# A change to a kernel

A Trainium2 kernel in raw Bass. Each change is traced through the code before it is run; then its result is given, and at the end why.

## The inputs

From the reference program:

~~~python
kernel_name = 'mk_flamingo_gated_d4_seqx_r4_e1ae16'
~~~

The reference program's inputs, by name, type and shape:

~~~text
x: float32 [8, 256, 256]
ctx_1024: float32 [8, 77, 256]
mask_BxS2_bf1: bool [8, 77]
g_xattn: float32 [4]
g_ffn: float32 [4]
L0_xattn_fm_w: float32 [16, 16]
L0_xattn_fm_b: float32 [16]
L0_xattn_fc_w: float32 [256, 512]
L0_xattn_fc_b: float32 [256]
L0_ffn_weight: float32 [256, 256]
L1_xattn_Wq: float32 [256, 256]
L1_xattn_bq: float32 [256]
L1_xattn_Wk: float32 [256, 256]
L1_xattn_bk: float32 [256]
L1_xattn_Wv: float32 [256, 256]
L1_xattn_bv: float32 [256]
L1_ffn_W1: float32 [1024, 256]
L1_ffn_b1: float32 [1024]
L1_ffn_W2: float32 [256, 1024]
L1_ffn_b2: float32 [256]
L2_xattn_wq_w: float32 [256, 256]
L2_xattn_wq_b: float32 [256]
L2_xattn_wk_w: float32 [256, 256]
L2_xattn_wk_b: float32 [256]
L2_xattn_wv_w: float32 [256, 256]
L2_xattn_wv_b: float32 [256]
L2_xattn_wo_w: float32 [256, 256]
L2_xattn_wo_b: float32 [256]
L2_ffn_router_w: float32 [8, 256]
L2_ffn_w1: float32 [8, 256, 1024]
L2_ffn_w2: float32 [8, 1024, 256]
L3_xattn_W1: float32 [256, 256]
L3_xattn_b1: float32 [256]
L3_xattn_W2: float32 [256, 256]
L3_xattn_b2: float32 [256]
L3_xattn_gamma: float32 [256]
L3_xattn_beta: float32 [256]
L3_ffn_weights: float32 [256, 256]
L3_ffn_scale: float32 [256]
L3_ffn_bias: float32 [256]
~~~

## The kernel

This version passes the check below. Parts that the changes do not touch are left out, as marked.

~~~python
B, S, D = 8, 256, 256
P = 128
CH = D // P
TT = B * S // P
TB = S // P
KEYS = 77
NK = B * KEYS
HALF = NK // 2
HEADS = 16
HG = 4
GR = HEADS // HG
GK = HG * KEYS
FF = 4 * D
E = 8
# ... lines 15 to 17 left out
MT = B * S * 2 // P + E - 1
PAIRS = B // 2
# ... lines 20 to 24 left out
def build(nc, a, out, phases=8):
# ... lines 26 to 34 left out
    with ctx:
        def sb(name, shape, dt=f32):
            return ctx.enter_context(nc.sbuf_tensor(name, shape, dt))
        def sem(name):
            return ctx.enter_context(nc.semaphore(name))
        seeds = []
        def counted(name):
            s = sem(name)
            seeds.append(s)
            return Share(s, 0)
# ... lines 45 to 47 left out
            def past(self, n):
                return n + (self.base + 1)
# ... lines 50 to 73 left out
        def apart(eng):
            eng.sem_inc(s_apart, 1)
        x = sb("x", [P, TT, D])
        xkeep = sb("xkeep", [P, TT, D])
        experts = sb("experts", [P, 2 * E * CH * FF])
        EW = CH * FF
        EARLY = 5
        arena_at = [EARLY * EW]
        def arena(n, parts=P):
            at = arena_at[0]
            arena_at[0] += n
            assert arena_at[0] <= 2 * E * EW
            return experts[0:parts, at:at + n]
# ... lines 87 to 96 left out
        tern1 = arena(EW // 2).bitcast(bf16).rearrange("p (c n) -> p c n", c=CH)
        tern2 = arena(EW // 2).bitcast(bf16).rearrange("p (c n) -> p c n", c=FF // P)
# ... lines 99 to 103 left out
        top = [arena(TB * HG * PADDED) for _ in range(2)]
# ... lines 105 to 107 left out
        b1bc = arena(FF)
# ... lines 109 to 112 left out
        vtmp = experts[:, kb_at:kb_at + EW]
        hmag = [xkeep[:, 4 * u:4 * u + 4, :].rearrange("p t d -> p (t d)") for u in range(2)]
        kb0, kb1 = (k[:, :, :].rearrange("p g n -> p (g n)") for k in kb)
        xq = [k[:, 0:S].bitcast(bf16).rearrange("p (t d) -> p t d", t=TB) for k in (kb0, kb1)]
        hq = [k[:, S:S + FF // 2].bitcast(bf16) for k in (kb0, kb1)]
        stage1 = xkeep[:, 0:8, :].rearrange("p t d -> p (t d)")
        stage2 = xkeep[:, 8:16, :].rearrange("p t d -> p (t d)")
        ident = sb("ident", [P, P])
        identb = sb("identb", [P, P], bf16)
        ones = sb("ones", [P, P])
        ctxT = sb("ctxT", [P, CH, NK])
        ctxn = sb("ctxn", [KEYS, B, D])
# ... lines 125 to 131 stand in the diff
        rows = arena(2 * D, KEYS).rearrange("p (k n) -> p k n", k=2)
        cols = sb("cols", [P, 16])
        gates = sb("gates", [P, 2 * 4])
        graw = sb("graw", [P, 2 * 4])
        st = [sb(f"st{i}", [P, TB, 6]) for i in range(2)]
        mv = [sb(f"mv{i}", [P, TB, 2]) for i in range(2)]
# ... lines 138 to 156 left out
        w3a, w3b, w3f = (xkeep[:, 2 * k:2 * k + 2, :] for k in range(3))
        bc3 = xkeep[:, 6:10, :]
        b2row, gamg, betg = (xkeep[:, 13 + k, :] for k in range(3))
        def rows7(k):
            at = EARLY * EW + 2 * k * TB * D
            return [experts[:, at + p * TB * D:at + (p + 1) * TB * D].rearrange("p (t d) -> p t d", t=TB)
                    for p in range(2)]
        xl, xa, xb, ya, xbT = (rows7(k) for k in range(5))
        rwT = sb("rwT", [P, CH, E])
        lg = [sb(f"lg{i}", [P, TB, E]) for i in range(2)]
        ix = [sb(f"ix{i}", [P, TB, 8], u32) for i in range(2)]
        topv = sb("topv", [P, TT, 2])
        topi = sb("topi", [P, TT, 2])
        lower = sb("lower", [P, P])
        iota = sb("iota", [P, P + 4 * TT + MT])
        rown = sb("rown", [P, MT], i32)
        dest = sb("dest", [P, MT], i32)
        gate2 = sb("gate2", [P, TT, 2])
# ... lines 175 to 182 stand in the diff
        xe = [v.rearrange("p (t d) -> p t d", t=TB) for v in post[0:2]]
        xeT = post[2].rearrange("p (c s) -> p c s", c=CH)
        ye = post[3].rearrange("p (t d) -> p t d", t=TB)
# ... lines 186 to 192 stand in the diff
        ps = [ctx.enter_context(nc.psum_tensor(f"ps{i}", [P, 2, 512], f32)) for i in range(4)]
        def bank(i):
            return ps[i // 2][:, i % 2, :]
        xs_d = nc.dram_tensor("expert_in", [TT * P, D], f32).ap()
        yt_d = nc.dram_tensor("token_out", [3 * B * S + MT * P, D], f32).ap()
        L = (0, 1, 2, 3, 4)
# ... lines 199 to 203 left out
        s_w = {n: sem(f"s_w{n}") for n in (0, 1, 2, 3, 4, 5, 7)}
        s_we = sem("s_we")
# ... lines 206 to 265 left out
        rt_v = counted("rt_v")
        rt_a = counted("rt_a")
        rt_p = counted("rt_p")
        routed = counted("routed")
# ... lines 270 to 274 left out
        inv_s = counted("inv_s")
        s_ld = [sem(f"s_ld{u}") for u in range(3)]
        s_st = [sem(f"s_st{u}") for u in range(3)]
        s_y = [sem(f"s_y{u}") for u in range(4)]
        own_v = Tally(sem("own_v"))
        own_p = Tally(sem("own_p"))
# ... lines 281 to 289 stand in the diff
        r7 = sem("r7")
        n7 = sem("n7")
        t7 = sem("t7")
        k7 = sem("k7")
        sc7 = sem("sc7")
        sb7 = sem("sb7")
# ... lines 296 to 321 left out
        g7 = sem("g7")
        w8p = sem("w8p")
        inv_d = sem("inv_d")
# ... lines 325 to 330 left out
        def least(n):
            return max(n, 0) if isinstance(n, int) else n
        def bit_steps(eng, step):
            for k in range(-4, 3):
                step(0, k)
            with eng.Fori(0, 2) as r:
# ... lines 337 to 340 left out
        def ahead_steps(eng, step):
            step(-1, False, True)
            with eng.Fori(0, PAIRS - 1) as q:
# ... lines 344 to 356 left out
        def late(n):
            return E * EW + n * EW
        N4 = SC
        val2 = vall[:, 0:B * HEADS * 32].rearrange("p (b h e) -> p b h e", b=B, h=HEADS)
        pair2 = vall[:, 0:B * HEADS * 32].rearrange("p (b c s h e) -> p b c s h e", b=B, c=CH, s=2, h=HG)
# ... lines 362 to 366 left out
        def _(sp):
            xv = a["x"].rearrange("b (t p) d -> p (b t) d", p=P)
            sp.dma_start(ident[:, :], a["ident"]).then_inc(s_ctx, 16)
            sp.dma_start(ctxn[:, :, :], a["ctx"].rearrange("b k d -> k b d")).then_inc(s_ctx, 16)
            for dst, key in ((lower, "lower"), (iota, "iota"), (hsel, "hsel"), (cols, "cols")):
                sp.dma_start(dst[:, :], a[key]).then_inc(s_cst, 16)
# ... lines 373 to 375 left out
            sp.dma_start(fmw[:, :, :], a["fmw"]).then_inc(s_w[0], 16)
            sp.dma_start(gb[:, :, :], a["outb"].partition_broadcast(P)).then_inc(s_w[0], 16)
            sp.dma_start(x[:, :, :], xv).then_inc(s_x, 16)
            sp.dma_start(fcw[:, :, :], a["fcw"].rearrange("(c p) n -> p c n", p=P)).then_inc(s_w[0], 16)
            sp.dma_start(sgw[:, :, :], a["sgw"].rearrange("(c p) n -> p c n", p=P)).then_inc(s_w[1], 16)
            for w, key in ((w1q, "w1q"), (w1k, "w1k"), (w1v, "w1v")):
                sp.dma_start(w[:, :, :], a[key].rearrange("(c p) n -> p c n", p=P)).then_inc(s_w[2], 16)
            sp.dma_start(stage1.rearrange("p (c n) -> p c n", c=CH), a["bw1"].rearrange("(c p) n -> p c n", p=P)).then_inc(s_w[3], 16)
            sp.dma_start(b1bc, a["bb1"].partition_broadcast(P)).then_inc(s_w[3], 16)
            sp.dma_start(b2bc, a["bb2"].partition_broadcast(P)).then_inc(s_w[3], 16)
            for w, key in ((w2q, "w2q"), (w2k, "w2k"), (w2v, "w2v")):
                sp.dma_start(w[:, :, :], a[key].rearrange("(c p) n -> p c n", p=P)).then_inc(s_w[4], 16)
            sp.dma_start(w2o[:, :, :], a["w2o"].rearrange("(c p) n -> p c n", p=P)).then_inc(s_w[4], 16)
            sp.dma_start(mrow8[:, :], a["mask"].partition_broadcast(P)).then_inc(s_w[4], 16)
            sp.dma_start(rwT[:, :, :], a["rw"].rearrange("(c p) n -> p c n", p=P)).then_inc(s_w[5], 16)
            sp.wait_ge(s_seeded, 1)
            if phases >= 3:
                sp.wait_ge(done[0].sem, done[0].past(TT))
                sp.dma_start(stage2.rearrange("p (c n) -> p c n", c=FF // P),
                             a["bw2"].rearrange("(c p) n -> p c n", p=P)).then_inc(s_w[3], 16)
            if phases >= 6:
                def first(e):
                    sp.dma_start(experts[:, e * EW:(e + 1) * EW].rearrange("p (c n) -> p c n", c=CH),
                                 a["ew1"][e].rearrange("(c p) n -> p c n", p=P)).then_inc(s_we, 16)
                def second(e):
                    sp.dma_start(experts[:, late(e):late(e) + EW].rearrange("p (c n) -> p c n", c=FF // P),
                                 a["ew2"][e].rearrange("(c p) n -> p c n", p=P)).then_inc(s_we, 16)
# ... lines 403 to 414 left out
                for w, key in ((w3a, "w3a"), (w3b, "w3b"), (w3f, "w3f")):
                    sp.dma_start(w, a[key].rearrange("(c p) n -> p c n", p=P)).then_inc(s_w[7], 16)
                sp.dma_start(bc3, a["bc3"].partition_broadcast(P)).then_inc(s_w[7], 16)
                sp.dma_start(xkeep[:, 13:14, :], a["b2"].partition_broadcast(P)).then_inc(s_w[7], 16)
                for u in range(3):
                    sp.wait_ge(s_st[u], MT // 3 * 16)
# ... lines 421 to 431 left out
        def _(gp):
# ... lines 433 to 444 left out
            def heads_keys(n, bb, batches=(0, 1)):
                for p in batches:
# ... lines 447 to 449 left out
                    dst = kb[p].rearrange("p g (h k) -> p g h k", h=HG)
                    src = kall[:, :, bass.ds(b * KEYS, KEYS)].unsqueeze(2).broadcast_to([P, GR, HG, KEYS])
                    sel = hsel[:, 0:4].unsqueeze(1).unsqueeze(3).broadcast_to([P, GR, HG, KEYS])
                    nc.gpsimd.tensor_tensor(dst, src, sel, ALU.mult).then_inc(kb_s[n].sem, 1)
# ... lines 454 to 528 left out
            if phases >= 4:
# ... lines 530 to 544 left out
                def top_mask(i):
# ... lines 546 to 548 left out
                    nc.gpsimd.tensor_tensor(dv, dv, mrow[:, b * KEYS:(b + 1) * KEYS].unsqueeze(1)
                                            .broadcast_to([P, TB * HG, KEYS]), ALU.add).then_inc(mk_s, 1)
# ... lines 551 to 604 left out
            if phases >= 6:
                gp.wait_ge(inv_h, 1)
                nc.gpsimd.tensor_tensor(spots[:, :, 1, :], here, iota[:, P + 2 * TT:P + 4 * TT].unsqueeze(2)
                                        .broadcast_to([P, 2 * TT, MT]), ALU.mult).then_inc(inv_q, 1)
# ... lines 609 to 611 left out
                for j in range(MT + 6):
                    if j < MT:
                        gp.wait_ge(m_xp.sem, m_xp.past(max(j - 2, 0)))
                        gp.indirect_dma_start(xsb[j % 3], None, xs_d,
                                              bass.IndirectOffsetOnAxis(ap=rown[:, j:j + 1], axis=0)
                                              ).then_inc(s_ld[j % 3], 16)
                    if j == 6:
                        gp.wait_ge(inv_d, 1)
                    if j >= 6:
                        u = (j - 6) % 3
                        gp.wait_ge(m_ys.sem, m_ys.past(j - 5))
                        gp.indirect_dma_start(yt_d, bass.IndirectOffsetOnAxis(ap=dest[:, j - 6:j - 5], axis=0),
                                              ysb[u], None).then_inc(s_st[u], 16)
# ... lines 625 to 637 left out
            def post_beta(b):
                two = x[:, TB * b:TB * b + TB, :]
                if b == 0:
                    gp.wait_ge(g7, 2)
                gp.wait_ge(n7, b + 1)
                nc.gpsimd.tensor_tensor(two, two, betg.unsqueeze(1).broadcast_to([P, TB, D]), ALU.add).then_inc(bet7, 1)
# ... lines 644 to 655 left out
        def _(ac):
# ... lines 657 to 659 left out
            def copy(dst, src):
                return nc.scalar.activation(dst, src, ACT.Copy)
            def turned(n, bb, used, per):
                for p in range(2):
                    ac.wait_ge(xtp[n].sem, xtp[n].past(2 * bb + p + 1))
                    ac.wait_ge(used.sem, used.past(per * bb))
                    copy(xnT[p][:, :, :].rearrange("p c s -> p (c s)"), bank(p)).then_inc(xts[n].sem, 1)
            ac.wait_ge(s_cst, 7 * 16)
            nc.scalar.activation(gates[:, :], graw[:, :], ACT.Tanh).then_inc(s_gate.sem, 1)
            for c in range(CH):
                for h in range(2):
                    ac.wait_ge(s_ctp.sem, s_ctp.past(2 * c + h + 1))
                    copy(ctxT[:, c, h * HALF:(h + 1) * HALF], bank(2 * c + h)[:, 0:HALF]).then_inc(s_cta.sem, 1)
# ... lines 673 to 677 left out
            def queries(bb):
                for p in range(2):
                    ac.wait_ge(q_p[0].sem, q_p[0].past(2 * bb + p + 1))
                    nc.scalar.activation(wk[p][:, :, :].rearrange("p (u g) s -> p u (g s)", u=2),
                                         ps[1 - p][:, :, :], ACT.Exp, bias=cols[:, 0:1]).then_inc(q_s[0].sem, 1)
            def heads(n):
                def step(bb, s, ahead):
# ... lines 685 to 700 left out
                    if live(i, ahead):
# ... lines 702 to 705 left out
                        copy(oT[i % 2][:, j // 2, :], bank(6 + i % 2)[:, 0:S]).then_inc(ot_s[n].sem, 1)
# ... lines 707 to 710 left out
            def single(n, bb):
# ... lines 712 to 715 left out
                for p in range(2):
                    ac.wait_ge(pt_p[n].sem, pt_p[n].past(2 * bb + p + 1))
                    ac.wait_ge(pv_p[n].sem, pv_p[n].past(2 * bb))
                    copy(pt[p][:, 0:S], bank(6 + p)[0:KEYS, 0:S]).then_inc(pt_s[n].sem, 1)
# ... lines 720 to 740 left out
            if phases >= 3:
# ... lines 742 to 746 left out
                def bit_step(r, k):
                    t, b, p = 4 * r + k, 2 * r + (k + 1) // 2, (k + 1) // 2 % 2
                    if k % 2 and (k + 1) // 2 < B and k >= -1:
                        ac.wait_ge(xtp[3].sem, xtp[3].past(b + 1))
                        ac.wait_ge(h_p.sem, h_p.past(least(2 * b - 2)))
                        copy(xnT[p][:, 0, :].bitcast(bf16), bank(4)[:, 0:S].bitcast(bf16)).then_inc(xts[3].sem, 1)
# ... lines 753 to 769 left out
            if phases >= 4:
# ... lines 771 to 778 left out
                def top_turned(q):
                    for p in range(2):
# ... lines 781 to 783 left out
                        copy(xnT[p][:, :, :].rearrange("p c s -> p (c s)"), bank(4 + p)).then_inc(xts[4].sem, 1)
                def top_queries(q, p):
                    ac.wait_ge(q_p[4].sem, q_p[4].past(2 * q + p + 1))
                    for m in range(CH):
                        nc.scalar.activation(wk[p][:, CH * (q % 2) + m, :], bank(4 + p)[:, m * S:(m + 1) * S], ACT.Identity,
                                             bias=cols[:, 12 + m:13 + m], scale=-0.25).then_inc(q_s[4].sem, 1)
                def top_scores(i):
# ... lines 791 to 794 left out
                    nc.scalar.activation(topv8[u][:, :, 0:KEYS].rearrange("p (t h) k -> p t h k", t=TB),
                                         ps[u][:, :, 0:GK].rearrange("p t (h k) -> p t h k", h=HG),
# ... lines 797 to 813 left out
                def top_turned_probs(i):
# ... lines 815 to 817 left out
                    nc.scalar.activation(pt[i % 2][:, :].rearrange("p (u n) -> p u n", u=2), ps[2][0:KEYS, :, :],
                                         ACT.Copy).then_inc(pt_s[4].sem, 1)
                def top_out(i):
# ... lines 821 to 824 left out
                    copy(oT[u][:, CH * (q % 2) + j // 4, :], bank(6 + u)[:, 0:S]).then_inc(oc_s, 1)
# ... lines 826 to 852 left out
            if phases >= 5:
                ac.wait_ge(done[4].sem, done[4].past(TT))
                def step5(q, own, ahead):
                    if ahead:
                        for p in range(2):
                            ac.wait_ge(nrm[5].sem, nrm[5].past(2 * q + 2 + p + 1))
                            copy(xkeep[:, bass.ds(4 * q + 4 + 2 * p, 2), :], xn[p][:, :, :]).then_inc(keep_s.sem, 1)
                        turned(5, q + 1, lg_p, 2)
                ahead_steps(ac, step5)
                ac.wait_ge(rt_v.sem, rt_v.past(2))
                nc.scalar.activation(gate2[:, :, 1], gate2[:, :, 0], ACT.Exp).then_inc(rt_a.sem, 1)
            if phases >= 6:
# ... lines 865 to 891 stand in the diff
                                               scale=scale[:, t, :])
                return ins
            def post_relu(b):
                p = b % 2
                ac.wait_ge(w17, b + 1)
                if b >= 2:
                    ac.wait_ge(w27, b - 1)
                for m in range(CH):
                    ins = nc.scalar.activation(wk[p][:, m, :], bank(4)[:, m * S:(m + 1) * S], ACT.Relu,
                                               bias=cols[:, 9 + m:10 + m])
                ins.then_inc(re7, 1)
            def post_norm8(b):
# ... lines 904 to 911 left out
                copy(xeT.rearrange("p c s -> p (c s)"), bank(6)).then_inc(k8, 1)
            def post_norm7(b):
# ... lines 914 to 922 left out
                copy(xnT[p][:, :, :].rearrange("p c s -> p (c s)"), bank(0)).then_inc(k7, 1)
# ... lines 924 to 935 left out
            def post_turned(b):
# ... lines 937 to 940 left out
                copy(xbT[p].rearrange("p c s -> p (c s)"), bank(3)).then_inc(ke7, 1)
            def post_probs(b):
# ... lines 943 to 946 left out
                copy(pt[p][:, 0:S], bank(1)[0:KEYS, S:2 * S]).then_inc(pt7, 1)
# ... lines 948 to 965 left out
        def _(ve):
# ... lines 967 to 992 left out
            ve.wait_ge(s_w[0], 3 * 16)
            ve.wait_ge(s_ctx, 2 * 16)
            nc.vector.tensor_copy(identb[:, :], ident[:, :]).then_inc(s_set.sem, 1)
# ... lines 996 to 1046 left out
            if phases >= 1:
                ve.wait_ge(s_w[1], 16)
# ... lines 1049 to 1064 left out
            def single_soft(n, bb, p):
# ... lines 1066 to 1070 left out
                nc.vector.tensor_tensor(pr[p][:, :, 0:KEYS], sv, mx[p][:, 0:TB].unsqueeze(2)
                                        .broadcast_to([P, TB, KEYS]), ALU.subtract).then_inc(sc_r[n].sem, 1)
# ... lines 1073 to 1078 left out
            if phases >= 2:
                ve.wait_ge(done[1].sem, done[1].past(TT))
                if phases >= 3:
                    ve.wait_ge(s_w[3], 4 * 16)
# ... lines 1083 to 1101 left out
                for j in range(4):
                    ve.wait_ge(prep_p[2].sem, prep_p[2].past(4 + j + 1))
                    nc.vector.tensor_tensor(vall[:, j * 512:(j + 1) * 512].rearrange("p (h d) -> p h d", h=2),
                                            bank(4 + j)[0:KEYS, :].rearrange("p (h d) -> p h d", h=2),
                                            rows[:, 0:1, :].broadcast_to([KEYS, 2, D]), ALU.add).then_inc(prep_v[2].sem, 1)
# ... lines 1107 to 1202 left out
            if phases >= 4:
# ... lines 1204 to 1217 left out
                def drop_least(i):
# ... lines 1219 to 1229 left out
                    for half in range(2):
                        ve.wait_ge(tk_r.sem, tk_r.past(base + half + 1))
# ... lines 1232 to 1234 left out
                    for half in range(2):
                        ve.wait_ge(tk_r.sem, tk_r.past(base + half + 3))
# ... lines 1237 to 1239 left out
                    for half in range(2):
                        ve.wait_ge(tk_r.sem, tk_r.past(base + half + 5))
# ... lines 1242 to 1244 left out
                def top_residual(q, m, k):
# ... lines 1246 to 1251 left out
                    nc.vector.scalar_tensor_tensor(row, src, gates[:, 2:3], row, ALU.mult, ALU.add).then_inc(done[4].sem, 1)
                top_stats(0)
                ve.wait_ge(s_w[4], 5 * 16)
# ... lines 1255 to 1272 left out
            if phases >= 5:
                ve.wait_ge(done[4].sem, done[4].past(TT))
                def step5(q, own, ahead):
# ... lines 1276 to 1289 left out
                    for p in range(2):
                        for t in range(TB):
                            ve.wait_ge(rt_m.sem, rt_m.past(4 * q + 2 * p + t + 1))
                            apart(ve)
                            nc.vector.max_index(ix[p][:, t, :], m8[p][:, t, :], lg[p][:, t, :]).then_inc(rt_i.sem, 1)
                    for p in range(2):
                        ve.wait_ge(rt_i.sem, rt_i.past(4 * q + 2 * p + 2))
                        nc.vector.tensor_copy(topv[:, bass.ds(4 * q + 2 * p, 2), :], m8[p][:, 0:2, 0:2]).then_inc(rt_c.sem, 1)
                        nc.vector.tensor_copy(topi[:, bass.ds(4 * q + 2 * p, 2), :], ix[p][:, :, 0:2]).then_inc(rt_c.sem, 1)
# ... lines 1299 to 1301 left out
                oh3 = oh.rearrange("p (q e) -> p q e", e=E)
                c5.link(nc.vector.tensor_tensor(oh3, iota[:, 0:E].unsqueeze(1).broadcast_to([P, 2 * TT, E]),
                                                topi[:, :, :].rearrange("p t k -> p (t k)").unsqueeze(2)
                                                .broadcast_to([P, 2 * TT, E]), ALU.is_equal))
                c5.link(nc.vector.tensor_tensor(gate2[:, :, 0], topv[:, :, 1], topv[:, :, 0], ALU.subtract))
                lead, own = 8 * 16, slice(8 * 16, 24 * 16)
                til, til2, til3, end = small[:, 0:12], small[:, 12:24], small[:, 24:36], small[:, 36:44]
                off, raw = small[:, 48:64], small[:, 64:80]
                where, tl, rr, pos = (small[:, 96 + 32 * k:128 + 32 * k] for k in range(4))
                one = small[:, 224:240]
                c5.step(nc.vector.memset(sum0[:, 0:lead], 0.0))
                c5.step(nc.vector.memset(sum1[:, 0:lead], 0.0))
                c5.step(nc.vector.memset(small[:, 0:36], 0.0))
                ve.wait_ge(rt_p.sem, rt_p.past(1))
                c5.link(nc.vector.tensor_copy(sum0[:, own], bank(1)[:, 0:256]))
                for k in range(4):
                    src, dst = (sum0, sum1) if k % 2 == 0 else (sum1, sum0)
                    far = 16 << k
                    c5.link(nc.vector.tensor_tensor(dst[:, own], src[:, own], src[:, lead - far:24 * 16 - far], ALU.add))
# ... lines 1321 to 1334 left out
                c5.link(nc.vector.tensor_tensor(cumo.rearrange("p (t n) -> p t n", t=TT),
                                                cum.rearrange("p (t n) -> p t n", t=TT),
                                                off.unsqueeze(1).broadcast_to([P, TT, 16]), ALU.add))
                c5.link(nc.vector.tensor_tensor(hit, cumo, oh, ALU.mult))
                c5.link(nc.vector.tensor_reduce(where, hit.rearrange("p (q e) -> p q e", e=E), AX.X, ALU.add))
# ... lines 1340 to 1343 left out
                nc.vector.tensor_tensor(here, iota[:, 0:MT].unsqueeze(1).broadcast_to([P, 2 * TT, MT]),
                                        rr.unsqueeze(2).broadcast_to([P, 2 * TT, MT]), ALU.is_equal).then_inc(inv_h, 1)
                ve.wait_ge(inv_h, 1)
                c5.link(nc.vector.tensor_scalar(spots[:, :, 0, :], here, iota[:, P:P + 1], None, ALU.mult))
                def places(k):
                    if k >= 2:
                        ve.wait_ge(inv_p.sem, inv_p.past(k - 1))
                    nc.vector.tensor_tensor(onehot[k % 2],
                                            iota[:, 0:P].unsqueeze(1).broadcast_to([P, 8, P]),
                                            tl[:, 8 * k:8 * k + 8].unsqueeze(2).broadcast_to([P, 8, P]), ALU.is_equal
# ... lines 1354 to 1357 left out
                vt, v1, v2, v3, v4 = (ptall[:, k * MT:(k + 1) * MT] for k in range(5))
                c5.link(nc.vector.tensor_copy(vt, bank(2)[:, MT:2 * MT]))
                c5.link(nc.vector.scalar_tensor_tensor(v1, vt, float(P), bank(2)[:, 0:MT], ALU.mult, ALU.add))
                c5.step(nc.vector.tensor_scalar(v2, vt, 15.5, -2048.0, ALU.is_ge, ALU.mult))
                c5.link(nc.vector.tensor_scalar(v3, vt, 31.5, -2048.0, ALU.is_ge, ALU.mult))
                c5.link(nc.vector.tensor_tensor(v4, v2, v1, ALU.add))
                nc.vector.tensor_tensor(rown[:, :], v4, v3, ALU.add).then_inc(inv_s.sem, 1)
                past = ptall[:, 5 * MT:5 * MT + 7 * MT].rearrange("p (n e) -> p n e", e=E - 1)
                ef = here.rearrange("p q j -> p (q j)").bitcast(f32)[:, 0:MT]
                c5.link(nc.vector.tensor_tensor(past, iota[:, 0:MT].unsqueeze(2).broadcast_to([P, MT, E - 1]),
                                                end[:, 0:E - 1].unsqueeze(1).broadcast_to([P, MT, E - 1]), ALU.is_ge))
# ... lines 1369 to 1397 stand in the diff
            c5.link(nc.vector.tensor_scalar(one, gate2[:, :, 1], 1.0, None, ALU.add))
            c5.link(nc.vector.reciprocal(gate2[:, :, 0], one))
            c5.link(nc.vector.tensor_tensor(cum2, gate2[:, :, 1], gate2[:, :, 0], ALU.mult))
            c5.link(nc.vector.tensor_copy(gate2[:, :, 1], cum2))
# ... lines 1402 to 1415 stand in the diff
                if b >= 2:
                    ve.wait_ge(taken, b - 1)
                for t in range(TB):
                    ve.wait_ge(own_v.sem, at[t])
                    ins = nc.vector.bn_aggr(means[p][:, t, :], stats[p][:, t, :])
# ... lines 1421 to 1433 left out
            def post_soft(b):
# ... lines 1435 to 1441 left out
                nc.vector.tensor_tensor(pr[p][:, :, 0:KEYS], sv, mx[p][:, 0:TB].unsqueeze(2)
                                        .broadcast_to([P, TB, KEYS]), ALU.subtract).then_inc(sb7, 1)
# ... lines 1444 to 1461 left out
            def post_scaled(b):
                p = b % 2
                ve.wait_ge(za7, b + 1)
                n = own_v.mark(nc.vector.tensor_tensor(xa[p], xa[p], bc3[:, 0:1, :].broadcast_to([P, TB, D]), ALU.mult))
# ... lines 1466 to 1468 left out
                nc.vector.tensor_tensor(xb[p], xa[p], bc3[:, 1:2, :].broadcast_to([P, TB, D]), ALU.add).then_inc(xb7, 1)
# ... lines 1470 to 1476 left out
            def post_gated(b):
# ... lines 1478 to 1480 left out
                n = own_v.mark(nc.vector.tensor_tensor(ya[p], ya[p], gamg.unsqueeze(1).broadcast_to([P, TB, D]),
# ... lines 1482 to 1487 left out
            def post_out(b):
# ... lines 1489 to 1493 left out
                nc.vector.scalar_tensor_tensor(two, ye, gates[:, 7:8], two, ALU.mult, ALU.add).then_inc(d8, 1)
# ... lines 1495 to 1512 left out
        def _(pe):
# ... lines 1514 to 1613 left out
            pe.wait_ge(s_w[0], 3 * 16)
# ... lines 1615 to 1642 left out
            def values(n, wval):
                for b in range(B):
                    dst = bank(4 + b // 2)[0:KEYS, (b % 2) * D:(b % 2 + 1) * D]
# ... lines 1646 to 1650 left out
            if phases >= 2:
                pe.wait_ge(done[1].sem, done[1].past(TT))
                pe.wait_ge(s_w[2], 3 * 16)
# ... lines 1654 to 1699 left out
            if phases >= 3:
                pe.wait_ge(done[2].sem, done[2].past(TT))
                pe.wait_ge(prep_v[3].sem, prep_v[3].past(16))
                pe.wait_ge(s_w[4], 5 * 16)
                keys(4, w2k)
                def values_out(b):
                    dst = bank(5 + b % 3)[0:KEYS, 0:D]
# ... lines 1707 to 1714 left out
                def bit_step(r, k):
                    t = 4 * r + k
                    first = isinstance(r, int) and r == 0
# ... lines 1718 to 1763 left out
            if phases >= 4:
# ... lines 1765 to 1794 left out
                def top_probs(i):
# ... lines 1796 to 1802 left out
                    for h in range(HG):
                        for t in range(TB):
                            at = (h % 2) * S + t * P
                            ins = nc.tensor.transpose(ps[2][0:KEYS, h // 2, at:at + P],
                                                      pr[i % 2][:, t, h * KEYS:(h + 1) * KEYS], ident[:, :])
                    ins.then_inc(pt_p[4].sem, 1)
                def top_values(i):
# ... lines 1810 to 1814 left out
                    for h in range(HG):
                        ins = nc.tensor.matmul(bank(6 + u)[32 * h:32 * h + 32, 0:S], val2[:, 2 * q + u, j // 2 * HG + h, :],
                                               pt[u][:, h * S:(h + 1) * S], start=s2 == 0, stop=s2 == 1)
                    ins.then_inc(pv_p[4].sem, 1)
                def top_final(q, m, k):
# ... lines 1820 to 1824 left out
                    for h in range(CH):
                        dst = bank(m)[:, h * P:(h + 1) * P] if q == PAIRS - 1 else ps[(k + 1) % 2][:, h, 512 - P:512]
                        for g in range(CH):
                            ins = nc.tensor.matmul(dst, oT[p][:, CH * (q % 2) + g, t * P:(t + 1) * P],
# ... lines 1829 to 1855 left out
            if phases >= 5:
                pe.wait_ge(done[4].sem, done[4].past(TT))
                pe.wait_ge(s_w[5], 16)
                def step5(q, own, ahead):
                    if own:
                        for p in range(2):
                            pe.wait_ge(xts[5].sem, xts[5].past(2 * q + p + 1))
                            pe.wait_ge(rt_l.sem, rt_l.past(2 * q))
                            for t in range(TB):
                                for c in range(CH):
                                    ins = nc.tensor.matmul(bank(2 + p)[:, t * E:(t + 1) * E],
# ... lines 1867 to 1876 left out
                for k in range(4):
                    pe.wait_ge(inv_v.sem, inv_v.past(k + 1))
                    for v in range(8):
                        ins = nc.tensor.matmul(bank(2)[:, 0:2 * MT], onehot[k % 2][:, v, :],
                                               spots[:, 8 * k + v, :, :], start=k == 0 and v == 0,
                                               stop=k == 3 and v == 7)
                    ins.then_inc(inv_p.sem, 1)
# ... lines 1884 to 1943 stand in the diff
                    for t in range(TB):
                        ins = nc.tensor.transpose(dst[:, c * S + t * P:c * S + (t + 1) * P],
                                                  src[:, t, c * P:(c + 1) * P], ident[:, :])
                return ins
            def post_second(b):
# ... lines 1949 to 1952 left out
                for t in range(TB):
                    dst = bank(5)[:, t * D:(t + 1) * D]
                    for c in range(CH):
                        nc.tensor.matmul(dst, wk[p][:, c, t * P:(t + 1) * P], w3b[:, c, :], start=c == 0, stop=False)
                    ins = nc.tensor.matmul(dst, row0[:, :], b2row, start=False, stop=True)
# ... lines 1958 to 1963 left out
            def post_last(b):
                pe.wait_ge(k8, b + 1)
                pe.wait_ge(w8p, 3)
                if b:
                    pe.wait_ge(d8, b)
                for t in range(TB):
                    dst = bank(7)[:, t * D:(t + 1) * D]
                    for c in range(CH):
                        nc.tensor.matmul(dst, xeT[:, c, t * P:(t + 1) * P], w3f[:, c, :], start=c == 0, stop=False)
                    ins = nc.tensor.matmul(dst, row0[:, :], bc3[:, 3, :], start=False, stop=True)
# ... lines 1974 to 1993 left out
            def post_flipp(b):
# ... lines 1995 to 1997 left out
                for t in range(TB):
                    ins = nc.tensor.transpose(bank(1)[0:KEYS, S + t * P:S + (t + 1) * P], pr[b % 2][:, t, 0:KEYS],
                                              ident[:, :])
                ins.then_inc(tp7, 1)
            def post_first(b):
# ... lines 2003 to 2005 left out
                for m in range(CH):
                    for c in range(CH):
                        ins = nc.tensor.matmul(bank(4)[:, m * S:(m + 1) * S], w3a[:, c, m * P:(m + 1) * P],
# ... lines 2009 to 2094 left out
~~~

## The check

Each version is built for the chip and then run in the instruction-level simulator with its race detector on. The run must end, and the outputs must be finite and agree with the reference within bounds. A version can fail by a data race, a semaphore race, a deadlock, NaN or inf, wrong values, a read of memory that it has not written, or a refusal by the build. The simulator fills memory that was never written with NaN and refuses most reads of bytes that still belong to an earlier tile.

## Change 1, to the kernel above

~~~diff
--- before.py
+++ after.py
@@ -125,7 +125,7 @@
         xn = [sb(f"xn{i}", [P, TB, D]) for i in range(2)]
         xnT = [sb(f"xnT{i}", [P, CH, S]) for i in range(2)]
         wk = [sb(f"wk{i}", [P, 4, S]) for i in range(2)]
-        ptall = sb("ptall", [P, 2 * HG * S + P])
+        ptall = sb("ptall", [P, 2 * HG * S + 304])
         pt = [ptall[0:KEYS, i * HG * S:(i + 1) * HG * S] for i in range(2)]
         oT = [xkeep[:, 8 + 4 * i:12 + 4 * i, :] for i in range(2)]
         row0 = sb("row0", [P, P])
@@ -175,8 +175,8 @@
         eid = sb("eid", [P, MT], i32)
         xsb = [xn[0][:, 0, :], xn[0][:, 1, :], xn[1][:, 0, :]]
         xTb = [v.rearrange("p (c s) -> p c s", c=CH) for v in (xnT[0][:, 0, :], xnT[0][:, 1, :], xnT[1][:, 0, :])]
-        hid = wk[0]
-        hidT = wk[1][:, :, :].rearrange("p c s -> p (c s)")
+        tilew = ptall[:, 0:CH * FF].rearrange("p (v c n) -> p v c n", v=2, c=CH)
+        hidT = [w[:, :, :].rearrange("p c s -> p (c s)") for w in wk]
         ysb = [xkeep[:, 10 + u, :] for u in range(3)]
         got = experts[:, 0:2 * TT * D].rearrange("p (b k t d) -> p b k t d", b=B, k=2, t=TB)
         post = [experts[:, 15360 + TB * D * k:15360 + TB * D * (k + 1)] for k in range(4)]
@@ -186,7 +186,7 @@
         onehot = [w[:, 0:2, :].rearrange("p c s -> p (c s)").bitcast(bf16).rearrange("p (v n) -> p v n", n=P) for w in wk]
         spots = ptall[:, 0:2 * TT * MT].bitcast(bf16).rearrange("p (q i j) -> p q i j", i=2, j=MT)
         here = ptall[:, 2 * TT * MT:3 * TT * MT].bitcast(bf16).rearrange("p (q j) -> p q j", j=MT)
-        small = ptall[:, 3 * TT * MT:2 * HG * S + P]
+        small = ptall[:, 2 * HG * S:2 * HG * S + 304]
         sum0, sum1 = (v[:, :, :].rearrange("p t d -> p (t d)")[:, 0:384] for v in (xn[0], xnT[0]))
         cum, cumo = xn[1][:, 1, :], xn[1][:, 0, :]
         oh, hit = xnT[1][:, 1, :], xnT[1][:, 0, :]
@@ -281,9 +281,9 @@
         m_xp = counted("m_xp")
         m_xs = counted("m_xs")
         m_h = counted("m_h")
+        m_hh = counted("m_hh")
+        m_w = counted("m_w")
         m_g = counted("m_g")
-        m_tp = counted("m_tp")
-        m_ts = counted("m_ts")
         m_y = counted("m_y")
         m_ys = counted("m_ys")
         c7 = sem("c7")
@@ -865,27 +865,20 @@
                 ac.wait_ge(routed.sem, routed.past(1))
                 def gelu(j):
                     ac.wait_ge(m_h.sem, m_h.past(j + 1))
-                    ac.wait_ge(m_tp.sem, m_tp.past(j))
-                    nc.scalar.activation(hid[:, :, :].rearrange("p (v c) s -> p v (c s)", v=2), ps[0][:, :, :],
+                    if j >= 2:
+                        ac.wait_ge(m_y.sem, m_y.past(j - 1))
+                    nc.scalar.activation(hidT[j % 2].rearrange("p (v n) -> p v n", v=2), ps[j % 2][:, :, :],
                                          ACT.Gelu).then_inc(m_g.sem, 1)
-                def result(j, u, k):
+                def result(j):
                     ac.wait_ge(m_y.sem, m_y.past(j + 1))
-                    if not (isinstance(k, int) and k == 0):
-                        ac.wait_ge(s_st[u], 16 * k)
-                    copy(ysb[u], bank(4)[:, 0:D]).then_inc(m_ys.sem, 1)
-                gelu(0)
-                for j in range(3):
-                    gelu(j + 1)
-                    result(j, j, 0)
-                with ac.Fori(1, (MT - 3) // 3) as r:
-                    for u in range(3):
-                        j = r * 3 + u + 1
+                    if j >= 3:
+                        ac.wait_ge(s_st[j % 3], 16 * (j // 3))
+                    copy(ysb[j % 3], bank(4)[:, 0:D]).then_inc(m_ys.sem, 1)
+                for j in range(MT + 1):
+                    if j < MT:
                         gelu(j)
-                        result(j - 1, u, r)
-                for j in range(MT - 2, MT):
-                    gelu(j)
-                    result(j - 1, (j - 1) % 3, (j - 1) // 3)
-                result(MT - 1, (MT - 1) % 3, (MT - 1) // 3)
+                    if j >= 1:
+                        result(j - 1)
             def post_norm(dst, src, scale, shift):
                 for t in range(TB):
                     ins = nc.scalar.activation(dst[:, t, :], src[:, t, :], ACT.Identity, bias=shift[:, t:t + 1],
@@ -1369,29 +1362,44 @@
                 c5.link(nc.vector.tensor_reduce(ef, past, AX.X, ALU.add))
                 c5.link(nc.vector.tensor_copy(eid[:, :], ef))
                 ve.sem_inc(routed.sem, 1)
+                def tile_weights(j, v):
+                    if j:
+                        half = m_h if v == 0 else m_hh
+                        ve.wait_ge(half.sem, half.past(j))
+                    e = ve.value_load(eid[0:1, j:j + 1], min_val=0, max_val=E - 1)
+                    for c in range(CH):
+                        ins = nc.vector.tensor_copy(tilew[:, v, c, :],
+                                                    experts[:, bass.ds(e * EW + (c * FF + v * 512), 512)])
+                    ins.then_inc(m_w.sem, 1)
+                ve.wait_ge(routed.sem, routed.past(1))
+                ve.wait_ge(s_we, 2 * E * 16)
+                tile_weights(0, 1)
                 c5.step(nc.vector.tensor_scalar(v2, v1, 2047.5, None, ALU.is_lt))
                 c5.settle()
                 c5.link(nc.vector.tensor_tensor(v3, v2, iota[:, P + 4 * TT:P + 4 * TT + MT], ALU.mult))
                 nc.vector.tensor_tensor(dest[:, :], v1, v3, ALU.add).then_inc(inv_d, 1)
+                ve.wait_ge(inv_d, 1)
+                tile_weights(0, 0)
             if phases >= 6:
-                def rows_in(j, u):
+                for j in range(MT):
+                    if j >= 2:
+                        tile_weights(j - 1, 1)
+                        tile_weights(j - 1, 0)
                     ve.wait_ge(m_xp.sem, m_xp.past(j + 1))
-                    nc.vector.tensor_copy(xTb[u], bank(5)[:, 0:D].rearrange("p (c s) -> p c s", c=CH)).then_inc(m_xs.sem, 1)
-                def hidden(j):
-                    ve.wait_ge(m_tp.sem, m_tp.past(j + 1))
-                    ve.wait_ge(m_y.sem, m_y.past(j))
-                    nc.vector.tensor_copy(hidT.rearrange("p (v n) -> p v n", v=2), ps[1][:, :, :]).then_inc(m_ts.sem, 1)
-                rows_in(0, 0)
-                with ve.Fori(0, (MT - 3) // 3) as r:
-                    for u in range(3):
-                        j = r * 3 + u + 1
-                        rows_in(j, (u + 1) % 3)
-                        hidden(j - 1)
-                for j in range(MT - 2, MT):
-                    rows_in(j, j % 3)
-                    hidden(j - 1)
-                hidden(MT - 1)
+                    nc.vector.tensor_copy(xTb[j % 3], bank(5)[:, 0:D].rearrange("p (c s) -> p c s", c=CH)
+                                          ).then_inc(m_xs.sem, 1)
+                for v in (1, 0):
+                    tile_weights(MT - 1, v)
+            ve.wait_ge(s_w[7], 5 * 16)
+            for dst, k in ((gamg, 0), (betg, 1)):
+                nc.vector.tensor_scalar(dst, bc3[:, k, :], gates[:, 3:4], None, ALU.mult).then_inc(g7, 1)
+            nc.vector.tensor_scalar(w3f, w3f, 0.0, 2.0, ALU.is_ge, ALU.mult).then_inc(w8p, 1)
+            ve.wait_ge(w8p, 1)
+            nc.vector.tensor_scalar(w3f, w3f, -1.0, None, ALU.add).then_inc(w8p, 1)
+            ve.wait_ge(w8p, 2)
+            nc.vector.tensor_tensor(w3f, w3f, bc3[:, 2:3, :].broadcast_to([P, CH, D]), ALU.mult).then_inc(w8p, 1)
             ve.wait_ge(rt_a.sem, rt_a.past(1))
+            ve.wait_ge(m_h.sem, m_h.past(MT))
             cum2 = small[:, 240:256]
             c5.link(nc.vector.tensor_tensor(hit, cum, oh, ALU.mult))
             c5.link(nc.vector.tensor_reduce(pos, hit.rearrange("p (q e) -> p q e", e=E), AX.X, ALU.add))
@@ -1402,14 +1410,6 @@
             c5.link(nc.vector.tensor_scalar(rr, pos, float(CAP), gates[:, 6:7], ALU.is_le, ALU.mult))
             g2 = gate2[:, :, :].rearrange("p t k -> p (t k)")
             c5.link(nc.vector.tensor_tensor(g2, g2, rr, ALU.mult))
-            ve.wait_ge(s_w[7], 5 * 16)
-            for dst, k in ((gamg, 0), (betg, 1)):
-                nc.vector.tensor_scalar(dst, bc3[:, k, :], gates[:, 3:4], None, ALU.mult).then_inc(g7, 1)
-            nc.vector.tensor_scalar(w3f, w3f, 0.0, 2.0, ALU.is_ge, ALU.mult).then_inc(w8p, 1)
-            ve.wait_ge(w8p, 1)
-            nc.vector.tensor_scalar(w3f, w3f, -1.0, None, ALU.add).then_inc(w8p, 1)
-            ve.wait_ge(w8p, 2)
-            nc.vector.tensor_tensor(w3f, w3f, bc3[:, 2:3, :].broadcast_to([P, CH, D]), ALU.mult).then_inc(w8p, 1)
             def post_stats(b, src, stats, means, taken, out):
                 p = b % 2
                 at = [own_v.mark(nc.vector.bn_stats(stats[p][:, t, :], src[:, t, :])) for t in range(TB)]
@@ -1884,60 +1884,44 @@
             if phases >= 6:
                 pe.wait_ge(routed.sem, routed.past(1))
                 pe.wait_ge(s_we, 2 * E * 16)
-                def rows_t(j, u, k):
-                    pe.wait_ge(s_ld[u], 16 * k + 16)
+                def rows_t(j):
+                    pe.wait_ge(s_ld[j % 3], 16 * (j // 3) + 16)
                     pe.wait_ge(m_xs.sem, m_xs.past(j))
                     for c in range(CH):
-                        ins = nc.tensor.transpose(bank(5)[:, c * P:(c + 1) * P], xsb[u][:, c * P:(c + 1) * P],
+                        ins = nc.tensor.transpose(bank(5)[:, c * P:(c + 1) * P], xsb[j % 3][:, c * P:(c + 1) * P],
                                                   ident[:, :])
                     ins.then_inc(m_xp.sem, 1)
-                def first(j, u):
+                def first(j):
                     pe.wait_ge(m_xs.sem, m_xs.past(j + 1))
-                    pe.wait_ge(m_g.sem, m_g.past(j))
-                    apart(pe)
-                    e = pe.value_load(eid[0:1, bass.ds(j, 1)], min_val=0, max_val=E - 1)
-                    for v in range(2):
-                        for c in range(CH):
-                            ins = nc.tensor.matmul(ps[0][:, v, :], xTb[u][:, c, :],
-                                                   experts[:, bass.ds(e * EW + (c * FF + v * 512), 512)],
-                                                   start=c == 0, stop=c == CH - 1)
-                    ins.then_inc(m_h.sem, 1)
-                def hidden_t(j):
+                    if j >= 2:
+                        pe.wait_ge(m_g.sem, m_g.past(j - 1))
+                    for v in (1, 0):
+                        pe.wait_ge(m_w.sem, m_w.past(2 * j + 2 - v))
+                        for k in range(FF // P // 2):
+                            for c in range(CH):
+                                ins = nc.tensor.matmul(ps[j % 2][:, v, k * P:(k + 1) * P],
+                                                       tilew[:, v, c, k * P:(k + 1) * P], xTb[j % 3][:, c, :],
+                                                       start=c == 0, stop=c == CH - 1)
+                        half = m_hh if v else m_h
+                        ins.then_inc(half.sem, 1)
+                def second(j):
                     pe.wait_ge(m_g.sem, m_g.past(j + 1))
-                    pe.wait_ge(m_ts.sem, m_ts.past(j))
-                    hv = hid[:, :, :].rearrange("p c s -> p (c s)")
+                    pe.wait_ge(m_ys.sem, m_ys.past(j))
+                    e = pe.value_load(eid[0:1, j:j + 1], min_val=0, max_val=E - 1)
                     for k in range(FF // P):
-                        ins = nc.tensor.transpose(ps[1][:, k // 4, (k % 4) * P:(k % 4 + 1) * P],
-                                                  hv[:, k * P:(k + 1) * P], ident[:, :])
-                    ins.then_inc(m_tp.sem, 1)
-                def second(j):
-                    pe.wait_ge(m_ts.sem, m_ts.past(j + 1))
-                    pe.wait_ge(m_ys.sem, m_ys.past(j))
-                    apart(pe)
-                    e = pe.value_load(eid[0:1, bass.ds(j, 1)], min_val=0, max_val=E - 1)
-                    for k in range(FF // P):
-                        ins = nc.tensor.matmul(bank(4)[:, 0:D], hidT[:, k * P:(k + 1) * P],
+                        ins = nc.tensor.matmul(bank(4)[:, 0:D], hidT[j % 2][:, k * P:(k + 1) * P],
                                                experts[:, bass.ds(e * EW + (E * EW + k * D), D)], start=k == 0,
                                                stop=k == FF // P - 1)
                     ins.then_inc(m_y.sem, 1)
-                rows_t(0, 0, 0)
-                rows_t(1, 1, 0)
-                first(0, 0)
-                with pe.Fori(0, (MT - 3) // 3) as r:
-                    for u in range(3):
-                        j = r * 3 + u + 1
-                        rows_t(j + 1, (u + 2) % 3, r if u == 0 else r + 1)
-                        hidden_t(j - 1)
-                        first(j, (u + 1) % 3)
+                rows_t(0)
+                rows_t(1)
+                for j in range(MT + 1):
+                    if 1 <= j < MT - 1:
+                        rows_t(j + 1)
+                    if j < MT:
+                        first(j)
+                    if j >= 1:
                         second(j - 1)
-                for j in range(MT - 2, MT):
-                    if j + 1 < MT:
-                        rows_t(j + 1, (j + 1) % 3, (j + 1) // 3)
-                    hidden_t(j - 1)
-                    first(j, j % 3)
-                    second(j - 1)
-                hidden_t(MT - 1)
-                second(MT - 1)
             pe.wait_ge(s_w[7], 5 * 16)
             def flip(dst, src):
                 for c in range(CH):
~~~

### Trace

1. Hunks in order.
   - `ptall` grows from 2048+128 to 2048+304 columns.
   - `hid` is dropped. `tilew` is `ptall[:, 0:2048]`, and `hidT` becomes both `wk` buffers.
   - `small` moves to `ptall[2048:2352]`.
   - Semaphores `m_tp`, `m_ts` go; `m_hh`, `m_w` come.
   - ScalarE: `gelu` reads `ps[j % 2]` and writes `hidT[j % 2]`. `result` uses static indices, unrolled.
   - VectorE: `tile_weights` copies expert halves with `value_load(eid)`. The row loop is unrolled, the gate work moves, and a wait on `m_h` is added.
   - TensorE: `first` yields the hidden rows already transposed, `hidden_t` goes, and `second` follows a static loop.

2. Sizes. MT = 32+7 = 39, TT = 16. `spots` is columns 0:1248 and `here` is 1248:1872. The old `small` was 1872:2176, 304 columns, and the new one is also 304. Its highest printed slice is `small[:, 240:256]`. `tilew` needs CH*FF = 2048 columns, so it ends where `small` begins. Growth is 176*4 = 704 bytes per partition; the total cannot be formed here.

3. Does `tile_weights(0, 1)` destroy live data? It writes columns 1024:2048, which cover the end of `spots`, all of `here`, and `ef`. TensorE finished `spots` before `bank(2)` was taken to `vt`. `ef` was consumed by `c5.link(nc.vector.tensor_copy(eid[:, :], ef))`, before the increment of `routed`. The values `v1`..`v4` are columns 39:195, in the other half. `tile_weights(0, 0)` overwrites those only after `dest` and `ve.wait_ge(inv_d, 1)`. The `rown` add read `v3`, `v4` earlier on the same FIFO engine, with linked instructions between. Closed.

4. Are the experts present? `ve.wait_ge(s_we, 2 * E * 16)` waits for all 16 loads at 16 each. Could that wait form a cycle with SP? The printed waits before the expert loads are on `s_seeded` and `done[0]`; any others are in left-out lines. TensorE already needed the same count before its first row transpose, but VectorE now needs it before `inv_d`. No printed SP line waits on `inv_d`. No failure follows from the printed lines.

5. Weight counts. VectorE produces (0,1), (0,0), (1,1), (1,0), and so on. TensorE waits `m_w.past(2 * j + 2 - v)`: v=1 gives 2j+1 and v=0 gives 2j+2.
   - j=0: 1, 2. j=20: 41, 42. j=38: 77, 78.
   - VectorE makes two for j=0, two each for 1..37 in the loop, and two for 38, which is 78.
   - Only the second `c` copy increments. The Trainium skill's PSUM page describes VectorE queues as strict FIFO, and an increment attached to an engine instruction fires on its completion. `tensor_copy` outputs do not feed another VectorE instruction here, so the same-engine read hazard does not arise.

6. Reuse of `tilew`. For j≥1 half 1 waits `m_hh.past(j)` and half 0 waits `m_h.past(j)`, the matching halves of `first(j-1)`. TensorE increments `m_hh` after v=1 and `m_h` after v=0. The skill's TensorE page has matmuls completing in program order, so the last matmul of each half covers it. Closed.

7. First trips, for deadlock.
   - VectorE: weights 0, rows 0, rows 1, then weights 1 (needs `first(0)`), rows 2.
   - TensorE: `rows_t(0)`, `rows_t(1)` (needs `m_xs` 1), `first(0)` (needs `m_xs` 1 and weights 0), `rows_t(2)` (needs `m_xs` 2), `first(1)` (needs weights 1), `second(0)`.
   - VectorE reaches rows 1 before blocking on `m_hh`, so `rows_t(2)` runs. Weights 1 need only `first(0)`. No cycle.
   - Middle, j=20: VectorE weights 19 need `first(18)`; rows 20 need `rows_t(20)`, issued before `first(19)`. `first(19)` needs weights 19. Closed.
   - Last: `rows_t(38)` is issued at loop value 37. Rows 38 follow weights 37, and weights 38 need `first(37)`. `first(38)` then runs, and value 39 runs `second(38)`.

8. `xTb` reuse. Row copy j writes `xTb[j % 3]`, read by `first(j-3)`. At j≥2 the preceding `tile_weights(j-1, …)` waited for both halves of `first(j-2)`, which is stronger. For j=0,1,2 the old `sum1` and `hit` contents have been consumed. `oh` and `cum` lie outside `xTb` and `xsb`.

9. After the loop VectorE writes `hit`, which is `xnT[1][:, 0, :]` = `xTb[2]`. The last tile has 38 % 3 = 2, so TensorE reads it in `first(38)`. Is that ordered? `ve.wait_ge(m_h.sem, m_h.past(MT))` waits for the second half of `first(38)`, and the first half is earlier. Closed by that added line.

10. ScalarE and PSUM. `gelu(j)` waits for `m_h` j+1, which implies the v=1 half too. `first(j)` writes `ps[j % 2]` after `m_g.past(j - 1)`, which is `gelu(j-2)`. `gelu(j)` overwrites `hidT[j % 2]` after `m_y.past(j - 1)`, which is `second(j-2)`. `second(j)` waits for `gelu(j)` and for `m_ys` j, so bank 4 is free. At first use banks 0 to 3 were drained before `routed`, and `onehot` in `wk` had been read before `bank(2)` was taken. Rows use bank 5. Closed.

11. Values. A matmul gives `tilew.T @ xTb`: 128 hidden units by 128 tokens at chunk 4v+k. The copy source is `c * FF + v * 512`, matching the expert layout. The flattened `hidT` has chunk k at `k * P`, exactly what `second` uses as the stationary operand. Each `start` clears the bank's bits, as the skill's PSUM page says, but the earlier column groups are complete and their data stays. No open group is harmed.

12. DMA ends. `rows_t(j)` waits `s_ld[j % 3]` at 16*(j//3)+16; the next load in that slot waits `m_xp`, so the count is exact. `result(j)` waits 16*(j//3) for store j-3, and the next store in that slot follows `m_ys`. SP's 13*16 matches 39/3.

13. `value_load` now occurs 78 times on VectorE and 39 times on TensorE, outside any loop and without `apart`. The waits ahead of them now carry constants instead of loop values. Whether straight-line loads exhaust registers is not shown; the Trainium skill does not say. The indices stay within 0..7, as `ef` sums seven comparisons.

14. Moved gate work: `gamg`, `betg` and `w3f` use `xkeep` rows behind `s_w[7]` as before, and their `w8p` counts still reach 3. The later `rr`, `one` and `cum2` use the relocated `small`, which `tilew` never touches. Later writers of `wk`, `pt` and the expert areas follow TensorE work that itself waited on `m_w`, on the printed lines.

15. No fault was found. The riskiest new access is the `hit` write over `xTb[2]`, closed by the wait on `m_h.past(MT)`. What remains open is the unseen SP gating of `s_we` and the register use of the unrolled loads. The forecast is a pass.

Verdict before the run: it passes the check (chance of passing: 77 in 100).

### Result

The version passed the check. It also gave the right result on a Trainium2 chip.

## Why change 1 passed

A near version failed with a data race:

~~~text
RaceCondition: Single-core race (core 0)
WRITE(xnT1) without proper synchronization with prior op READ(xnT1) which is PE instruction #2885, but this WRITE is only synchronized with PE instructions through #2874.
Prior Instruction I-15163 :  PE Matmult out=[dt.float32@ps0_set+640:[[1024, 128], [1, 128]]] in=[dt.float32@xnT1_set:[[512, 128], [1, 128]], dt.float32@ptall_set+1152:[[2352, 128], [1, 128]]] start_tensor_calc=True stop_tensor_calc=False tile_size=(128, 128) tile_position=(0, 0) 
[cut]
~~~

From that version to this one:

~~~diff
--- before.py
+++ after.py
@@ -1391,5 +1391,14 @@
                 for v in (1, 0):
                     tile_weights(MT - 1, v)
+            ve.wait_ge(s_w[7], 5 * 16)
+            for dst, k in ((gamg, 0), (betg, 1)):
+                nc.vector.tensor_scalar(dst, bc3[:, k, :], gates[:, 3:4], None, ALU.mult).then_inc(g7, 1)
+            nc.vector.tensor_scalar(w3f, w3f, 0.0, 2.0, ALU.is_ge, ALU.mult).then_inc(w8p, 1)
+            ve.wait_ge(w8p, 1)
+            nc.vector.tensor_scalar(w3f, w3f, -1.0, None, ALU.add).then_inc(w8p, 1)
+            ve.wait_ge(w8p, 2)
+            nc.vector.tensor_tensor(w3f, w3f, bc3[:, 2:3, :].broadcast_to([P, CH, D]), ALU.mult).then_inc(w8p, 1)
             ve.wait_ge(rt_a.sem, rt_a.past(1))
+            ve.wait_ge(m_h.sem, m_h.past(MT))
             cum2 = small[:, 240:256]
             c5.link(nc.vector.tensor_tensor(hit, cum, oh, ALU.mult))
@@ -1402,12 +1411,4 @@
             g2 = gate2[:, :, :].rearrange("p t k -> p (t k)")
             c5.link(nc.vector.tensor_tensor(g2, g2, rr, ALU.mult))
-            ve.wait_ge(s_w[7], 5 * 16)
-            for dst, k in ((gamg, 0), (betg, 1)):
-                nc.vector.tensor_scalar(dst, bc3[:, k, :], gates[:, 3:4], None, ALU.mult).then_inc(g7, 1)
-            nc.vector.tensor_scalar(w3f, w3f, 0.0, 2.0, ALU.is_ge, ALU.mult).then_inc(w8p, 1)
-            ve.wait_ge(w8p, 1)
-            nc.vector.tensor_scalar(w3f, w3f, -1.0, None, ALU.add).then_inc(w8p, 1)
-            ve.wait_ge(w8p, 2)
-            nc.vector.tensor_tensor(w3f, w3f, bc3[:, 2:3, :].broadcast_to([P, CH, D]), ALU.mult).then_inc(w8p, 1)
             def post_stats(b, src, stats, means, taken, out):
                 p = b % 2
~~~

The change could most easily break where VectorE writes `hit` after the expert loop. `hit` is `xnT[1][:, 0, :]`, the same bytes as `xTb[2]`. The last tile has 38 % 3 = 2, so `first(38)` on TensorE reads them.

VectorE's last expert waits come from `tile_weights(MT - 1, v)`. They reach count 38 on `m_hh` and `m_h`, which covers only `first(37)`. The old kernel was protected by `hidden(MT - 1)`: it waited for `hidden_t(38)`, queued after `first(38)`. That block is gone, and `ve.wait_ge(m_h.sem, m_h.past(MT))` takes over.

The near version lacks that line, and its message fits. `ptall_set+1152` is v=1, c=0, k=1 of `tilew` (1024+128), and `ps0_set+640` is v=1, k=1 (512+128). `ps0` means an even tile and the `xnT1` operand means j % 3 = 2, both true of 38. From #2874, eight matmuls of `second(36)` and three of `first(38)` give #2885, if only matmuls are numbered. The write is likely the first `hit` product, as the message does not name it.

The rule comes from the message: a write must be synchronized with the earlier read on another engine. The architecture page agrees that engines meet only through semaphores. The moved `gamg`, `betg` and `w3f` work puts a wait on `s_w[7]` ahead of the write, but that semaphore counts DMA loads, and no printed line ties those loads to `first(38)`.

The trace in hindsight. The forecast was right. Step 9 decided it: it found the `hit` write over `xTb[2]`, recounted 38 % 3 = 2 and named the closing wait, which is exactly what the near version lacks. It did not say what protected this in the old kernel. Step 3 on `spots` and step 10 on banks 0 to 3 rested partly on left-out waits, as did step 14 on later writers and step 4 on SP's gating. The pass settles these for the checker, and settles that the straight-line `value_load` calls of step 13 build. The separate chip run gave the right result.

To carry over. When a change removes a copy stage whose waits also covered another engine's last reads, compare the highest count the remaining waits reach with the last loop trip, and check every later write to an alias of that trip's buffer.
